# A change to a kernel

A Trainium2 kernel in raw Bass for eight cores. Each change is traced through the code before it is run; then its result is given, and at the end why.

## The inputs

From the reference program:

~~~python
kernel_name = 'mk_seq_postln_d1_jaxref_1024_76fb9e'
def setup_inputs(seed: int = 0):
    np.random.seed(seed)
    _w = jnp.asarray
    def _L0_attn_setup():
        import jax, jax.numpy as jnp
        import numpy as np
        N_HEADS = 16
        ROPE_BASE = 10000.0
        def _rope_tables(seq_len, d_head, dtype):
            inv_freq = 1.0 / ROPE_BASE ** (jnp.arange(0, d_head, 2, dtype=jnp.float32) / d_head)
            t = jnp.arange(seq_len, dtype=jnp.float32)
            freqs = t[:, None] * inv_freq[None, :]
            return (jnp.cos(freqs).astype(dtype), jnp.sin(freqs).astype(dtype))
        def _apply_rope(x, cos, sin):
            half = x.shape[-1] // 2
            x1, x2 = (x[..., :half], x[..., half:])
            return jnp.concatenate([x1 * cos - x2 * sin, x2 * cos + x1 * sin], axis=-1)
        key = jax.random.key(seed)
        k1, k2, k3 = jax.random.split(key, 3)
        d_model = 1024
        x = jax.random.normal(k1, (2, 2048, d_model), dtype=jnp.float32)
        w_qkv = jax.random.normal(k2, (d_model, 3 * d_model), dtype=jnp.float32) * d_model ** (-0.5)
        w_out = jax.random.normal(k3, (d_model, d_model), dtype=jnp.float32) * d_model ** (-0.5)
        return {'x': x, 'w_qkv': w_qkv, 'w_out': w_out}
    _L0_attn_in = _L0_attn_setup()
    def _L0_ffn_setup():
        import jax, jax.numpy as jnp
        import numpy as np
        HIDDEN = 1024
        INNER = 4096
        def _weight_quant(w):
            scale = 1.0 / jnp.clip(jnp.mean(jnp.abs(w)), 1e-05)
            wq = jnp.clip(jnp.round(w * scale), -1.0, 1.0) / scale
            return w + jax.lax.stop_gradient(wq - w)
        def _act_quant(x):
            scale = 127.0 / jnp.clip(jnp.max(jnp.abs(x), axis=-1, keepdims=True), 1e-05)
            xq = jnp.clip(jnp.round(x * scale), -128.0, 127.0) / scale
            return x + jax.lax.stop_gradient(xq - x)
        def _bitlinear(x, w):
            return jnp.einsum('bsi,oi->bso', _act_quant(x), _weight_quant(w))
        key = jax.random.key(seed)
        k0, k1, k2, k3 = jax.random.split(key, 4)
        x = jax.random.normal(k0, (4, 2048, HIDDEN), dtype=jnp.float32)
        w_gate = jax.random.normal(k1, (INNER, HIDDEN), dtype=jnp.float32) / np.sqrt(HIDDEN)
        w_up = jax.random.normal(k2, (INNER, HIDDEN), dtype=jnp.float32) / np.sqrt(HIDDEN)
        w_down = jax.random.normal(k3, (HIDDEN, INNER), dtype=jnp.float32) / np.sqrt(INNER)
        return {'x': x, 'w_gate': w_gate, 'w_up': w_up, 'w_down': w_down}
    _L0_ffn_in = _L0_ffn_setup()
    _d = {
        "L0_attn_x": _L0_attn_in["x"],
        "L0_attn_w_qkv": _L0_attn_in["w_qkv"],
        "L0_attn_w_out": _L0_attn_in["w_out"],
        "L0_ffn_w_gate": _L0_ffn_in["w_gate"],
        "L0_ffn_w_up": _L0_ffn_in["w_up"],
        "L0_ffn_w_down": _L0_ffn_in["w_down"],
    }
    _x0 = _d["L0_attn_x"]
    _d["L0_attn_x"] = jax.random.normal(jax.random.fold_in(jax.random.key(seed), 1), (8, 2048, 1024), dtype=_x0.dtype)
    del _x0
    return _d
~~~

## The kernel

This version passes the check below. Parts that the changes do not touch are left out, as marked.

~~~python
import contextlib
import numpy as np
import ml_dtypes
import concourse.bass as bass
import concourse.mybir as mybir
from concourse.bass_utils import run_bass_kernel_spmd
F32 = mybir.dt.float32
F16 = mybir.dt.float16
BF16 = mybir.dt.bfloat16
FP8 = mybir.dt.float8e4
AF = mybir.ActivationFunctionType
ALU = mybir.AluOpType
AXX = mybir.AxisListType.X
S = 2048
D = 1024
H = 16
DH = 64
NP = 8
INNER = 4096
NT = 16
NW = INNER * D
CSTAB = 25.0
UN = 2048
INV2PI = float(np.float32(1.0 / (2.0 * np.pi)))
TPI_HI = float(np.float32(2.0 * np.pi))
TPI_LO = float(np.float32(2.0 * np.pi - np.float64(np.float32(2.0 * np.pi))))
PI_CL = float(np.nextafter(np.float32(np.pi), np.float32(0.0)))
# ... lines 28 to 30 left out
CONST_VALS = [0.0, -CSTAB, 1e-5, RND16, -RND16]
NCST = 16
SB0 = 16512
SBEND = 229368
class Lane:
    def __init__(self, sem, embed):
        self.sem = sem
        self.embed = embed
        self.n = 0
        self.q = []
        self.seen = {}
    def need(self, after):
        want = []
        for tok in after:
            if tok is None:
                continue
            sem, val = tok
            if self.seen.get(sem.name, 0) >= val:
                continue
            self.seen[sem.name] = val
            want = [w for w in want if w[0].name != sem.name] + [tok]
        return want
    def do(self, fn, *after):
        self.n += 1
        self.q.append((fn, self.need(after), self.sem, 1))
        return (self.sem, self.n)
    def quiet(self, fn, *after):
        self.q.append((fn, self.need(after), None, 0))
    def dma(self, slot, out, in_, *after):
        slot.n += 16
        self.q.append((lambda e: e.dma_start(out=out, in_=in_),
                       self.need(after), slot.sem, 16))
        return (slot.sem, slot.n)
    def turn(self, slot, out, in_, *after):
        slot.n += 16
        self.q.append((lambda e: e.dma_start_transpose(out=out, in_=in_),
                       self.need(after), slot.sem, 16))
        return (slot.sem, slot.n)
    def emit(self, eng):
        for fn, want, sem, k in self.q:
            last = None
            if self.embed and want:
                last = want[-1]
                want = want[:-1]
# ... lines 75 to 82 left out
    def __init__(self, sem):
        self.sem = sem
        self.n = 0
    def tok(self):
        return (self.sem, self.n)
def build_program():
    nc = bass.Bass("TRN2", target_bir_lowering=False)
    d_x = nc.dram_tensor("x", [S, D], F32, kind="ExternalInput").ap()
    d_xu = nc.dram_tensor("xu", [8, 128, UN], F32, kind="ExternalInput").ap()
    d_wqk = nc.dram_tensor("wqk", [8, 128, UN], F32, kind="ExternalInput").ap()
    d_wv = nc.dram_tensor("wv", [4, 128, UN], F32, kind="ExternalInput").ap()
    d_wo = nc.dram_tensor("wo", [4, 128, UN], F32, kind="ExternalInput").ap()
    d_wg = nc.dram_tensor("wg", [16, 128, UN], F32, kind="ExternalInput").ap()
    d_wu = nc.dram_tensor("wu", [16, 128, UN], F32, kind="ExternalInput").ap()
    d_wd = nc.dram_tensor("wd", [16, 128, UN], F32, kind="ExternalInput").ap()
    d_cst = nc.dram_tensor("cst", [128, NCST], F32, kind="ExternalInput").ap()
    d_pos = nc.dram_tensor("pos", [128, 512], F32, kind="ExternalInput").ap()
    d_ones = nc.dram_tensor("ones", [128, 128], F32, kind="ExternalInput").ap()
    d_out = nc.dram_tensor("out", [S, D], F32, kind="ExternalOutput").ap()
    d_tern = [nc.dram_tensor(f"tern{m}", [128, 16 * UN], FP8, kind="Internal").ap()
              for m in range(2)]
    d_aor = nc.dram_tensor("aor", [NP, 128, S], BF16, kind="Internal").ap()
    d_hq = nc.dram_tensor("hqs", [NT, 128, INNER], F16, kind="Internal").ap()
    d_y1 = nc.dram_tensor("y1s", [NT, 128, D], F32, kind="Internal").ap()
    d_tab = nc.dram_tensor("tab", [3, 32, S], BF16, kind="Internal").ap()
    es = contextlib.ExitStack()
    with es:
        def sem(name):
            return es.enter_context(nc.semaphore(name))
        pe = Lane(sem("pe"), False)
        act = Lane(sem("act"), True)
        dve = Lane(sem("dve"), True)
        pool = Lane(sem("pool"), True)
        sp = Lane(sem("sp"), False)
        def slots(name, n):
            return [Slot(sem(f"{name}{i}")) for i in range(n)]
        place = {"n": 0}
        def at(name, off, shape, dt):
            place["n"] += 1
            size = int(np.prod(shape[1:])) * mybir.dt.size(dt)
            assert SB0 + off + size <= SBEND, (off, shape)
            t = nc.alloc_sbuf_tensor_at(f"{name}_{place['n']}", [shape[0], int(np.prod(shape[1:]))],
                                        dt, offset=SB0 + off)
            v = t[:]
            if len(shape) == 3:
                v = v.rearrange("p (a b) -> p a b", a=shape[1])
            if len(shape) == 4:
                v = v.rearrange("p (a b c) -> p a b c", a=shape[1], b=shape[2])
            return v
        K = 1024
        cst = at("cst", 0, [128, NCST], F32)
        ones = at("ones", 320, [128, 128], F32)
        part = at("part", 832, [128, 3, 16], F32)
        wsc = at("wsc", 1024, [128, 16], F32)
        tiny = at("tiny", 1088, [128, 64], F32)
        dsc = at("dsc", 64, [128, NT], F32)
        st2 = at("st2", 128, [128, 40], F32)
        st = at("st", 1344, [128, 180], F32)
        onesb = at("onesb", 2080, [128, 64], BF16)
        O = 2208
        o_xT = O
        o_V = o_xT + 32 * K
        o_QK = o_V + 32 * K
        o_cs = o_QK + 24 * K
        o_E = o_cs + 8 * K
        o_LR = o_E + 10 * K
        o_ao = o_LR + 8 * K
        o_wqk = o_ao + 2 * K
        o_swp = o_wqk + 8 * K
        o_pb = o_swp + 8 * K
        o_ring = o_pb + 16 * K
        xT = at("xT", o_xT, [128, 8, S], BF16)
        V = at("V", o_V, [128, NT, H * DH], BF16)
        QK = [[at("QK", o_QK + (2 * b + w) * 4 * K, [128, S], BF16) for w in range(2)] for b in range(3)]
        cosT = at("cosT", o_cs, [128, S], BF16)
        sinT = at("sinT", o_cs + 4 * K, [128, S], BF16)
        E = [at("E", o_E + i * 2 * K, [128, 2, 512], BF16) for i in range(5)]
        Lb = [at("Lb", o_LR + i * 2 * K, [128, 512], F32) for i in range(2)]
        Rb = [at("Rb", o_LR + (2 + i) * 2 * K, [128, 512], F32) for i in range(2)]
        ao = [at("ao", o_ao + i * K, [128, 512], BF16) for i in range(2)]
        wqk = [at("wqk", o_wqk + i * 4 * K, [128, 8, 256], BF16) for i in range(2)]
        swp = [at("swp", o_swp + i * 4 * K, [128, S], BF16) for i in range(2)]
        wv = at("wv", o_pb, [128, 8, 1024], BF16)
        cmp_ = [at("cmp", o_pb + i * 4 * K, [128, UN], FP8) for i in range(2)]
        f8o = [at("f8o", o_pb + 8 * K + i * 2 * K, [128, UN], FP8) for i in range(4)]
        NR = 7
        ring = [at("ring", o_ring + i * 8 * K, [128, UN], F32) for i in range(NR)]
        tb = [at("tb", o_E + i * 2 * K, [128, 512], F32) for i in range(8)]
        tbb = [at("tbb", o_E + (16 + i) * K, [128, 512], BF16) for i in range(3)]
        TG = at("TG", o_xT, [128, 8, 4096], FP8)
        TD = at("TD", o_V, [128, 32, 1024], FP8)
        TU = at("TU", o_ring, [128, 8, 4096], FP8)
        wo = at("wo", o_wqk, [128, 8, 1024], BF16)
        h = at("h", o_QK, [128, 8, 512], F32)
        y2 = [at("y2", o_QK + 16 * K, [128, 1024], F32)]
        xqT = [at("xqT", o_cs + i * 2 * K, [128, 8, 128], BF16) for i in range(2)]
        sg = [at("sg", o_cs + 4 * K + i * K, [128, 512], BF16) for i in range(2)]
        hq = at("hq", o_E, [128, 8, 512], F16)
        hqT = at("hqT", o_LR, [128, 32, 128], BF16)
        y1 = [at("y1", o_pb + i * 4 * K, [128, 1024], F32) for i in range(2)]
        yr = [at("yr", o_pb + (2 + i) * 4 * K, [128, 1024], F32) for i in range(2)]
        o_tail = o_ring + 32 * K
        xt = [at("xt", o_tail + i * 8 * K, [128, 1024], F32) for i in range(2)]
        aot = [at("aot", o_tail + 4 * K + i * 8 * K, [128, 8, 128], BF16) for i in range(2)]
        xq = [at("xq", o_tail + 6 * K, [128, 1024], F16)]
        xraw = at("xraw", o_tail + 14 * K, [128, 8, 128], F16)
        hraw = at("hraw", o_tail + 16 * K, [128, 32, 128], F16)
        dstg = [at("dstg", o_tail + 16 * K, [128, UN], F32), at("dstg", o_LR, [128, UN], F32)]
        dcmp = [at("dcmp", o_QK + 16 * K + i * 2 * K, [128, UN], FP8) for i in range(2)]
        def banks(name, n=1):
            return es.enter_context(nc.psum_tensor(name, [128, n * 512], F32))[:]
        SC = [banks(f"sc_{i}", 2) for i in range(2)]
        AV = [banks(f"av_{i}") for i in range(2)]
        SU = banks("su")
        PJ = banks("pj")
        G = [SC[0][:, i * 512:(i + 1) * 512] for i in range(2)]
        U = [SC[1][:, i * 512:(i + 1) * 512] for i in range(2)]
        DN = AV
        OP = PJ
        def c_(i):
            return cst[:, i:i + 1]
        for i, v in enumerate(CONST_VALS):
            nc.const_aps.register(F32, v, c_(3 + i))
        s_c = slots("sc", 4)
        t_cst = sp.dma(s_c[0], cst, d_cst)
        t_pos = sp.dma(s_c[1], tb[0], d_pos)
        t_one = sp.dma(s_c[3], ones, d_ones)
        s_ring = slots("rg", NR)
        free = [None] * NR
        pend = []
        def load(src, i):
            t = sp.dma(s_ring[i], ring[i], src, free[i])
            pend.append((i, t))
        def take():
            return pend.pop(0)
        src = [d_wqk[0], d_xu[0], d_xu[1]] + [d_wv[i] for i in range(4)]
        src += [d_xu[i] for i in range(2, 8)]
        kinds = ["qk", "x", "x"] + ["v"] * 4 + ["x"] * 6
        wsrc = [d_wg, d_wu, d_wd]
        NK = 4
# ... lines 223 to 232 left out
        rest = bg[npre:]
        per = -(-len(rest) // 7)
        for c in range(7):
            if c + 2 < 8:
                k = next(k for k in range(len(rest)) if rest[k][0] != "B" or rest[k][2] < 16 - NK)
                seq += rest[:k] + [("qk", c + 2)]
                seq += rest[k:per]
# ... lines 240 to 242 left out
        def kept(u):
            return u[0] == "B" and u[2] >= 16 - NK
        def src_of(u):
            if u[0] == "qk":
                return d_wqk[u[1]]
            return wsrc[u[1]][u[2]]
# ... lines 249 to 251 left out
        def top_up(i):
            if nload["n"] < len(allsrc):
                load(allsrc[nload["n"]], i)
                nload["n"] += 1
        for i in range(NR):
            top_up(i)
        f_hi, f_lo = c_(0), c_(1)
        a1 = dve.do(lambda e: e.tensor_scalar(tb[1], tb[0], f_hi, 0.0, ALU.mult, ALU.add), t_cst, t_pos)
        a2 = dve.do(lambda e: e.scalar_tensor_tensor(tb[2], tb[0], f_lo, tb[1], ALU.mult, ALU.add), a1)
        a3 = dve.do(lambda e: e.tensor_scalar(tb[3], tb[2], INV2PI, RND32, ALU.mult, ALU.add), a2)
        a4 = dve.do(lambda e: e.tensor_scalar(tb[4], tb[3], -RND32, 0.0, ALU.add, ALU.add), a3)
        a5 = dve.do(lambda e: e.scalar_tensor_tensor(tb[5], tb[4], -TPI_HI, tb[2], ALU.mult, ALU.add), a4)
        a6 = dve.do(lambda e: e.scalar_tensor_tensor(tb[6], tb[4], -TPI_LO, tb[5], ALU.mult, ALU.add), a5)
        a7 = dve.do(lambda e: e.tensor_scalar(tb[7], tb[6], PI_CL, -PI_CL, ALU.min, ALU.max), a6)
        b1 = act.do(lambda e: e.activation(tbb[0], tb[7], AF.Sin), a7)
        b2 = act.do(lambda e: e.activation(tbb[1], tb[7], AF.Sin, scale=-1.0), a7)
        b3 = act.do(lambda e: e.activation(tb[1], tb[7], AF.Sin, scale=0.5), a7)
        a8 = dve.do(lambda e: e.tensor_tensor(tb[3], tb[1], tb[1], ALU.mult), b3)
        a9 = dve.do(lambda e: e.tensor_scalar(tbb[2], tb[3], -2.0, 1.0, ALU.mult, ALU.add), a8)
        s_t = slots("tb", 2)
        for k, tk in ((1, b2), (0, b1), (2, a9)):
            for q in range(4):
                pool.dma(s_t[0], d_tab[k][:, q * 512:(q + 1) * 512],
                         tbb[k][q * 32:(q + 1) * 32, :], tk)
        tt = s_t[0].tok()
        for b in range(4):
            pool.dma(s_t[1], cosT[b * 32:(b + 1) * 32, :], d_tab[2], tt)
            pool.dma(s_t[1], sinT[b * 32:(b + 1) * 32, :], d_tab[0 if b % 2 else 1], tt)
        t_tab = s_t[1].tok()
        t_tabw = s_t[0].tok()
        t_onb = pool.do(lambda e: e.memset(onesb, 1.0))
        alt = {"n": 0}
        def cast(dst, i, tk, *after):
            srcap = ring[i]
            if len(dst.shape) == 3:
                srcap = srcap.rearrange("p (a b) -> p a b", a=dst.shape[1])
            alt["n"] += 1
            if alt["n"] > 7 or (alt["n"] > 2 and alt["n"] % 2 == 1):
                t = dve.do(lambda e: e.tensor_copy(dst, srcap), tk, *after)
            else:
                t = act.do(lambda e: e.activation(dst, srcap, AF.Copy), tk, *after)
            free[i] = t
            top_up(i)
            return t
# ... lines 296 to 319 left out
        def proj_group(c, w, nb, bk="pj"):
            B = PJ if bk == "pj" else SU
# ... lines 322 to 349 left out
        def rope(c, w, t2):
            X, W = QK[c % 3][w], swp[w]
            def swap(bs):
                for b in bs:
                    o = b ^ 1
                    pool.dma(s_sw[w], W[b * 32:(b + 1) * 32, :], X[o * 32:(o + 1) * 32, :], t2, swp_free[w])
                if bs[0]:
                    later(11 if c else 5, lambda: finish(s_sw[w].tok()))
            def finish(ts):
                r1 = dve.do(lambda e: e.tensor_tensor(W, W, sinT, ALU.mult), ts, t_tab)
                r2 = dve.do(lambda e: e.tensor_tensor(X, X, cosT, ALU.mult))
                r3 = dve.do(lambda e: e.tensor_tensor(X, X, W, ALU.add), r1, r2)
                swp_free[w] = r3
                t_rope[(c, w)] = r3
# ... lines 364 to 367 left out
        def later(n, fn):
            todo.append((clock["n"] + n, fn))
        def tick():
            clock["n"] += 1
            due = [f for d, f in todo if d <= clock["n"]]
            todo[:] = [(d, f) for d, f in todo if d > clock["n"]]
            for f in due:
                f()
        def flush():
            while todo:
                tick()
        def pair_proj(c):
            out = []
            for w in (1, 0):
                for nb in range(4):
                    out += proj_group(c, w, nb)
            return out
        t_part = [None] * 3
        thr_due = []
        def run_thr():
            while thr_due:
                m = thr_due.pop(0)
                if t_thr[m] is None:
                    thresholds(m)
# ... lines 392 to 400 left out
        def bg_item():
# ... lines 402 to 411 left out
            if kind == "A":
                t = dve.do(lambda e: e.tensor_reduce(part[:, m, n:n + 1], ring[i], AXX, ALU.add,
                                                     apply_absolute_value=True), tk)
                t_part[m] = t
                if n >= 16 - NK and m < 2:
                    hold[(m, n)] = (i, t)
                else:
# ... lines 419 to 423 left out
            while t_thr[m] is None:
                if len(fill) % 8 == 0:
                    if m not in thr_due:
                        thr_due.append(m)
# ... lines 428 to 433 left out
            rs = wsc[:, m * 4:m * 4 + 1]
            t1 = dve.do(lambda e: e.tensor_scalar(cmp_[k], ring[i], rs, F8_STEP, ALU.mult, ALU.min, saturate=False),
                        tk, t_thr[m], cmp_free[k], t_wvdone["t"])
            t2 = dve.do(lambda e: e.tensor_scalar(f8o[k4], cmp_[k], -F8_STEP, 1.0 / F8_STEP,
                                                  ALU.max, ALU.mult, saturate=False),
                        t1, f8tok[k4])
            cmp_free[k] = t2
# ... lines 441 to 444 left out
            def store():
                sp.dma(slot, d_tern[m][:, n * UN:(n + 1) * UN], f8o[k4], t2)
                top_up(i)
            later(2, store)
        def thresholds(m):
            a = dve.do(lambda e: e.tensor_reduce(tiny[:, m:m + 1], part[:, m, :], AXX, ALU.add), t_part[m])
            t = pe.do(lambda e: e.matmul(PJ[:, 0:1], ones, tiny[:, m:m + 1], start=True, stop=True),
                      a, t_one, pj_free["pj"])
            me = wsc[:, m * 4 + 2:m * 4 + 3]
            t1 = dve.do(lambda e: e.tensor_scalar(me, PJ[:, 0:1], 1.0 / NW, 1e-5, ALU.mult, ALU.max), t)
            pj_free["pj"] = t1
            t2 = dve.do(lambda e: e.reciprocal(tiny[:, 8 + m:9 + m], me), t1)
            t_thr[m] = dve.do(lambda e: e.tensor_scalar(wsc[:, m * 4:m * 4 + 1], tiny[:, 8 + m:9 + m], F8_STEP, None,
                                                        ALU.mult), t2)
        VB = [SC[i // 2][:, (i % 2) * 512:(i % 2 + 1) * 512] for i in range(4)]
        vb_free = [None] * 4
        vn = 0
        bgacc = 0.0
        t_V = {}
        for nb in range(4):
            for pb in ((0,), (1,), (2, 3), ())[nb]:
# ... lines 466 to 468 left out
            for hf in range(2):
                for tq in range(4 * nb, 4 * nb + 4):
                    b = vn % 4
                    vn += 1
                    for kc in range(8):
# ... lines 474 to 481 left out
                        else:
                            t = pe.do(fn)
                    dst = V[:, tq, hf * 512:(hf + 1) * 512]
                    sv = VB[b]
                    vb_free[b] = act.do(lambda e, dst=dst, sv=sv: e.activation(dst, sv, AF.Copy), t)
                    t_V[(tq, hf)] = vb_free[b]
                    if nb >= 1:
                        bgacc += (npre + 1) / 24.0
                        if bgacc >= 1:
                            bgacc -= 1
                            bg_item()
                    tick()
            t_wvdone["t"] = t
        SC = [t.rearrange("p (a b) -> p a b", a=2) for t in SC]
        LAG = 3
        NE = 5
        steps = [(c, j, kc) for c in range(NP) for j in range(4) for kc in range(4 * j + 3)]
        def parts_of(s):
            c, j, kc = steps[s]
            if kc == 4 * j + 2:
                return [(kc, 256, 0), (kc + 1, 384, 256)]
            lo = max(0, kc - 4 * j) * 128
            return [(kc, lo, lo)]
        nstep = len(steps)
        t_exp = {}
        t_av = {}
        t_E = {}
        av_free = [None, None]
        su_free = pj_free["su"]
        r_free = [None, None]
        s_ao = slots("ao", 2)
        ao_last = [None, None]
        ao_tok = {}
        nfill = 0.0
        for c in range(1, NP):
            fill += pair_proj(c)
        bgdone = 0.0
        bgrate = len(seq) / float(nstep - 52)
        blk = {"n": 0}
        t_lastsc = None
        def scores(s):
            c, j, kc = steps[s]
            Q, Kt = QK[c % 3]
            out = SC[s % 2]
            toks = [t_rope[(c, 0)], t_rope[(c, 1)], t_exp.get(s - 2)]
            if s < 2:
                toks += [vb_free[2 * s], vb_free[2 * s + 1]]
            ps = parts_of(s)
            for k, lo, at_ in ps:
                for hh in range(2):
                    p0 = hh * 64
                    fn = lambda e, p0=p0, hh=hh, k=k, lo=lo, at_=at_: e.matmul(
                        out[:, hh, at_:at_ + 512 - lo], Kt[p0:p0 + 64, k * 128:(k + 1) * 128],
                        Q[p0:p0 + 64, j * 512 + lo:(j + 1) * 512], start=True, stop=True)
                    if hh == 1 and k == ps[-1][0]:
                        t = pe.do(fn)
                    else:
                        pe.quiet(fn, *toks)
                        toks = []
            Et = E[s % NE]
            more = [t_av.get(s - NE)]
            if s < NE:
                more += [t_tabw]
            a, z = ps[0][2], ps[-1][2] + 512 - ps[-1][1]
            t2 = act.do(lambda e: e.activation(Et[:, :, a:z], out[:, :, a:z], AF.Exp,
                                               bias=c_(4), scale=0.125), t, *more)
            t_exp[s] = t2
            if len(ps) == 2:
                tri = Et.rearrange("p a (b q) -> p a b q", q=256)[:, :, :, 0:128]
                t2 = pool.do(lambda e: e.affine_select(tri, tri, [[0, 2], [0, 2], [1, 128]], ALU.is_ge, 0.0,
                                                       base=0, channel_multiplier=-1), t2)
            elif kc >= 4 * j:
                tri = Et[:, :, a:a + 128]
                t2 = pool.do(lambda e: e.affine_select(tri, tri, [[0, 2], [1, 128]], ALU.is_ge, 0.0,
                                                       base=0, channel_multiplier=-1), t2)
            t_E[s] = t2
            return t
        def attend(s):
            c, j, kc = steps[s]
            n = 4 * c + j
            sp_ = kc == 4 * j + 2
            todo_ = [(0, s)] if kc == 0 else [(0, s), (1, s - 1), (1, s)] if kc == 1 else [(0, s), (1, s)]
            for what, q in todo_:
                ps = parts_of(q)
                for k, lo, at_ in ps:
                    for hh in range(2):
                        dst = (AV[n % 2], SU)[what][hh * 64:(hh + 1) * 64, lo:512]
                        w = (V[:, k, (2 * c + hh) * 64:(2 * c + hh + 1) * 64], onesb)[what]
                        end = sp_ and q == s and k == ps[-1][0]
                        fn = lambda e, hh=hh, w=w, dst=dst, q=q, k=k, lo=lo, at_=at_, end=end: e.matmul(
                            dst, w, E[q % NE][:, hh, at_:at_ + 512 - lo], start=k == 0, stop=end)
                        toks = []
                        if what == 0 and hh == 0:
                            toks = [t_E[s], t_V[(k, c // 4)], t_onb]
                            if k == 0:
                                toks += [av_free[n % 2]]
                        if what == 1 and hh == 0 and k == 0:
                            toks = [su_free]
                        if what == 1 and hh == 1 and k == ps[-1][0]:
                            t_av[q] = pe.do(fn)
                        else:
                            pe.quiet(fn, *toks)
            if sp_:
                finish_block(c, j, n, t_av[s])
        def finish_block(c, j, n, t):
            nonlocal su_free
            p = n % 2
            more = [t_tabw] if n < 2 else []
            e1 = act.do(lambda e: e.activation(Lb[p], SU, AF.Ln), t, *more)
            su_free = e1
            e2 = act.do(lambda e: e.activation(Rb[p], Lb[p], AF.Exp, scale=-1.0), e1, r_free[p])
            def norm():
                o = ao[p]
                n2 = dve.do(lambda e: e.tensor_tensor(o, AV[p], Rb[p], ALU.mult), e2, ao_last[p], *more)
                r_free[p] = n2
                av_free[p] = n2
                def store():
                    ao_tok[(c, j)] = ao_last[p] = sp.dma(s_ao[p], d_aor[c][:, j * 512:(j + 1) * 512], o, n2)
                later(2, store)
            later(4 if c < NP - 1 else 2, norm)
        s_w = slots("w2", 8)
        t_w = [[None] * 4, [None] * 4]
        def load_w(m, dst, cells, q, *after):
            n = cells // 4
            t_w[m][q] = sp.dma(s_w[4 * m + q], dst[:, n * q:n * (q + 1), :],
                                 d_tern[m][:, q * 8192:(q + 1) * 8192].rearrange(
                                     "p (a b) -> p a b", a=n), *after, *t_tern[m])
        s_in = slots("in", 4)
        s_out = slots("ot", 2)
        aot_free = [None, None]
        xt_free = [None, None]
        t_in = {}
        def load_tile(t):
            p = t % 2
            a = sp.dma(s_in[p], aot[p], d_aor.rearrange("c p s -> p c s")[:, :, t * 128:(t + 1) * 128],
                      aot_free[p], *[ao_tok[(c, t // 4)] for c in range(NP)])
            b = sp.dma(s_in[2 + p], xt[p], d_x[t * 128:(t + 1) * 128, :], xt_free[p])
            t_in[t] = (a, b)
        op_free = None
        s_xr = Slot(sem("xr"))
        s_hr = slots("hr", 4)
        xraw_free = [None]
        hraw_free = [None] * 4
        t_xraw = {}
        t_hraw = {}
        g_free = [None, None]
        u_free = [None, None]
        dn_free = [None, None]
        sg_free = [None, None]
        h_free = [None] * 8
        hq_free = [None] * 8
        xq_free = None
        xqT_free = [None, None]
        y1_free = [[], []]
        yr_free = [None, None]
        s_y1 = slots("y1", 2)
        s_yr = slots("yr", 2)
# ... lines 639 to 642 left out
        LAGD = 4
        gmean, umean, dmean = wsc[:, 2:3], wsc[:, 6:7], wsc[:, 10:11]
        def col(t, i):
            k = (t % 5) * 36 + i
            return st[:, k:k + 1]
        def cols(t, i, n):
            k = (t % 5) * 36 + i
            return st[:, k:k + n]
# ... lines 651 to 657 left out
        t_hqs = {}
        bank_free = {}
        def cols2(t, i, n):
            k = (t % 2) * 20 + i
            return st2[:, k:k + n]
# ... lines 663 to 665 left out
        def outproj(t, hf, cs=range(8)):
# ... lines 667 to 669 left out
            for c in cs:
                fn = lambda e, c=c: e.matmul(OP, aot[p][:, c, :], wo[:, c, hf * 512:(hf + 1) * 512],
                                             start=(c == 0), stop=(c == 7))
                if c == 0:
# ... lines 674 to 685 left out
            if hf == 1:
                aot_free[p] = tm
                xt_free[p] = a
                if t + 2 < NT:
                    load_tile(t + 2)
                tk1[t] = dve.do(lambda e: e.bn_aggr(cols(t, 12, 2), cols(t, 0, 12)), b)
        def norm1(t, mode):
            y = y1[t % 2]
            def rstd():
                if mode == "early":
                    a = act.do(lambda e: e.activation(col(t, 14), col(t, 13), AF.Ln, bias=c_(5)), tk1[t])
                    return act.do(lambda e: e.activation(col(t, 15), col(t, 14), AF.Exp, scale=-0.5), a)
                a = act.do(lambda e: e.activation(col(t, 14), col(t, 13), AF.Sqrt, bias=c_(5)), tk1[t])
                return dve.do(lambda e: e.reciprocal(col(t, 15), col(t, 14)), a)
            def scale(b):
                c = dve.do(lambda e: e.tensor_scalar(y, y, col(t, 12), col(t, 15), ALU.subtract, ALU.mult), b)
                t_y1s[t] = sp.dma(s_y1[t % 2], d_y1[t], y, c)
                d = dve.do(lambda e: e.tensor_reduce(col(t, 16), y, AXX, ALU.max, apply_absolute_value=True), c)
                f = dve.do(lambda e: e.tensor_scalar(col(t, 17), col(t, 16), 1e-5, 1.0 / 127.0,
                                                     ALU.max, ALU.mult), d)
                g = dve.do(lambda e: e.reciprocal(col(t, 18), col(t, 17)), f)
                dve.do(lambda e: e.tensor_tensor(col(t, 19), col(t, 17), gmean, ALU.mult))
                t_hs[t] = dve.do(lambda e: e.tensor_tensor(col(t, 20), col(t, 17), umean, ALU.mult))
                return g
            def quant(g):
                t_xq[t] = act.do(lambda e: e.activation(xq[0], y, AF.Identity, bias=c_(6), scale=col(t, 18)),
                                 g, xq_free)
                y1_free[t % 2] = [t_y1s[t], t_xq[t]]
                xturn(t)
# ... lines 715 to 725 left out
        def xturn(t):
            nonlocal xq_free
            xq_free = t_xraw[t] = sp.turn(s_xr, xraw, xq[0], t_xq[t], xraw_free[0])
        def xtrans(t):
            o = xqT[t % 2].rearrange("p a b -> p (a b)")
            t_xqT[t] = dve.do(lambda e: e.tensor_scalar(o, xraw.rearrange("p a b -> p (a b)"), -RND16, None, ALU.add),
                              t_xraw[t], xqT_free[t % 2])
            xraw_free[0] = t_xqT[t]
        def gateup(t, n):
            b = n % 2
            x_ = xqT[t % 2]
            for dst, W, wt in ((G[b], TG, t_w[0][n // 2]), (U[b], TU, t_w[1][n // 2])):
                fr = g_free[b] if dst is G[b] else u_free[b]
                for kc in range(8):
                    fn = lambda e, kc=kc, dst=dst, W=W: e.matmul(
                        dst, x_[:, kc, :], W[:, n, kc * 512:(kc + 1) * 512],
                        start=(kc == 0), stop=(kc == 7))
# ... lines 743 to 780 left out
        def hturn(t, g):
            t_hraw[g] = sp.turn(s_hr[g], hraw[:, g * 8:(g + 1) * 8, :], d_hq[t][:, g * 1024:(g + 1) * 1024],
                                t_hs_[(t, g)], hraw_free[g])
        def yload(t):
            t_yr[t] = sp.dma(s_yr[t % 2], yr[t % 2], d_y1[t], t_y1s[t], yr_free[t % 2])
        def htrans(t, g):
            o = hqT[:, g * 8:(g + 1) * 8, :].rearrange("p a b -> p (a b)")
            r = hraw[:, g * 8:(g + 1) * 8, :].rearrange("p a b -> p (a b)")
            t_hqT[g] = dve.do(lambda e: e.tensor_scalar(o, r, -RND16, None, ALU.add), t_hraw[g], t_dn.get(g))
            hraw_free[g] = t_hqT[g]
            if t + 1 < NT:
                hturn(t + 1, g)
# ... lines 793 to 817 left out
        def evac(t, banks_, tm):
            y = yr[t % 2]
            o = y2[0]
            for hf in range(2):
                sl = slice(hf * 512, (hf + 1) * 512)
                a = dve.do(lambda e, sl=sl, hf=hf: e.scalar_tensor_tensor(
                    o[:, sl], banks_[hf], dsc[:, t:t + 1], y[:, sl], ALU.mult, ALU.add),
                    tm[hf], t_yr[t], s_out[0].tok())
                bank_free[id(banks_[hf])] = a
                b = dve.do(lambda e, sl=sl, hf=hf: e.bn_stats(cols2(t, 6 * hf, 6), o[:, sl]), a)
            yr_free[t % 2] = a
            t_stat[t] = dve.do(lambda e: e.bn_aggr(cols2(t, 12, 2), cols2(t, 0, 12)), b)
        def norm2(t):
            o = y2[0]
            a = act.do(lambda e: e.activation(cols2(t, 14, 1), cols2(t, 13, 1), AF.Sqrt, bias=c_(5)), t_stat[t])
            b = dve.do(lambda e: e.reciprocal(cols2(t, 15, 1), cols2(t, 14, 1)), a)
            for hf in range(2):
                sl = slice(hf * 512, (hf + 1) * 512)
                c = dve.do(lambda e, sl=sl: e.tensor_scalar(o[:, sl], o[:, sl], cols2(t, 12, 1), cols2(t, 15, 1),
                                                            ALU.subtract, ALU.mult), b)
                sp.dma(s_out[0], d_out[t * 128:(t + 1) * 128, sl], o[:, sl], c)
        s_ds = slots("ds", 2)
        t_ds = {}
# ... lines 841 to 844 left out
        def dload(i):
            t_ds[i] = sp.dma(s_ds[i % 2], dstg[i % 2], d_wd[i], ds_free[i % 2])
        def dunit(i, step):
            k = i % 2
            if step == 0:
                rs = wsc[:, 8:9]
                t_op[i] = dve.do(lambda e: e.tensor_scalar(dcmp[k], dstg[k], rs, F8_STEP, ALU.mult, ALU.min,
                                                           saturate=False), t_ds[i], t_thr[2], dcmp_free[k])
                ds_free[k] = t_op[i]
                if i + 2 < 16:
                    dload(i + 2)
            else:
                o = TD[:, 2 * i:2 * i + 2, :].rearrange("p a b -> p (a b)")
                t_td[i] = dcmp_free[k] = dve.do(lambda e: e.tensor_scalar(o, dcmp[k], -F8_STEP, 1.0 / F8_STEP,
                                                                          ALU.max, ALU.mult, saturate=False),
                                                t_op[i], end1[0])
        stage = {"tg": 0, "tu": 0, "wo": 0, "in": 0}
        wo_in = []
        def tu(q):
            load_w(1, TU, 8, q, free[q])
        def put_wo(q):
            i, tk = wo_in[q]
            t_wo.append(dve.do(lambda e: e.tensor_copy(wo[:, 2 * q:2 * q + 2, :],
                                                       ring[i].rearrange("p (a b) -> p a b", a=2)),
                               tk, *wqk_free, *swp_free))
            free[i] = t_wo[-1]
            if i < 4:
                tu(i)
        def last_pair(s):
            nonlocal op_free, xq_free
            if not stage["tg"] and not fill:
                stage["tg"] = 1
                for q in range(4):
                    later(1 + 4 * q, lambda q=q: load_w(0, TG, 8, q, wqk_free[(NP - 1) % 2]))
            if not stage["tu"] and not seq and t_thr[2] is not None:
                stage["tu"] = 1
                wo_in.extend(take() for q in range(4))
                held = [i for i, tk in wo_in]
                for n, q in enumerate(q for q in range(4) if q not in held):
                    later(2 + 3 * n, lambda q=q: tu(q))
            if stage["tu"] and not stage["wo"] and all((NP - 1, w) in t_rope for w in range(2)):
                stage["wo"] = 1
                for q in range(4):
                    later(1 + q, lambda q=q: put_wo(q))
            if stage["wo"] and not stage["in"] and len(t_wo) == 4 and (NP - 1, 0) in ao_tok:
                stage["in"] = 1
                xt_free[:] = [free[4], free[5]]
                aot_free[:] = [free[4], free[5]]
                xq_free = free[4]
                xraw_free[0] = free[5]
# ... lines 895 to 911 left out
        for s in range(nstep + LAG):
            if s < nstep:
                c, j, kc = steps[s]
                if j == 0 and kc == 0:
                    while not all((c, w) in t_rope for w in range(2)):
                        if fill and len(fill) > 64 * (NP - 1 - c):
                            fill.pop(0)()
                        tick()
# ... lines 920 to 922 left out
                nfill += 2.7 if c == 0 else 1.78
                while fill and nfill >= 1:
                    if s == skip:
                        break
                    nfill -= 1
                    fill.pop(0)()
                    if len(fill) % 8 == 0:
                        skip = s + 1
                        break
                if len(fill) % 8 == 0:
                    run_thr()
            if s >= LAG:
                attend(s - LAG)
            tick()
            if c >= NP - 2:
                last_pair(s)
            bgdone += bgrate
            while seq and bgdone >= 1:
                bgdone -= 1
                bg_item()
        end1 = [(pe.sem, pe.n), (act.sem, act.n)]
        flush()
        assert 0 in t_xqT and 1 in t_xq
        ds_free[1] = r_free[1]
        g_free[:] = [t_exp[nstep - 2]] * 2
        u_free[:] = [t_exp[nstep - 1]] * 2
        bank_free[id(DN[0])], bank_free[id(DN[1])] = av_free
        dload(0)
        dload(1)
        for t in range(NT + LAGD):
            td = t - LAGD
            if t < NT:
                if t + 2 < NT:
                    outproj(t + 2, 0)
                if t == LAGD - 1:
                    pass
                if td >= 0:
                    yload(td)
                for n in range(8):
                    if 0 < t <= LAGD and n in (1, 2, 3):
                        hquant(t - 1, [n])
                    gateup(t, n)
                    if parts and n < 2:
                        parts.pop(0)()
                    if t < LAGD:
                        dunit(4 * t + n // 2, n % 2)
                    if n == 1 and t + 2 < NT:
                        outproj(t + 2, 1)
                    if td >= 0 and n % 2 == 0:
                        htrans(td, n // 2)
                    if n == 3 and td >= 1:
                        norm2(td - 1)
                    if n == 5 and t + 1 < NT:
                        xtrans(t + 1)
                    if n == 7 and t + 2 < NT:
                        norm1(t + 2, "apart" if t < LAGD else "whole")
                if t == LAGD - 1:
# ... lines 980 to 983 left out
                if td >= 0:
                    tm = down(td, DN)
                    if t + 1 < NT:
                        evac(td, DN, tm)
                    else:
                        held = (td, DN, tm)
            else:
                B = DN if (t - NT) % 2 else G
                if t == NT:
                    bank_free[id(G[0])], bank_free[id(G[1])] = g_free
                yload(td)
                for g in range(4):
# ... lines 996 to 1004 left out
        def _(e):
            sp.emit(e)
            for sl in s_out:
                if sl.n:
                    e.wait_ge(sl.sem, sl.n)
        @block.tensor
        def _(e):
            pe.emit(e)
        @block.scalar
        def _(e):
            act.emit(e)
        @block.vector
        def _(e):
            dve.emit(e)
        @block.gpsimd
        def _(e):
            pool.emit(e)
    return nc
def _units(w, cols):
    kk, nn = w.shape
    per = UN // cols
    a = w.reshape(kk // 128 // per, per, 128, nn // cols, cols)
    a = a.transpose(3, 0, 2, 1, 4).reshape(-1, 128, UN)
    return np.ascontiguousarray(a)
def kernel(L0_attn_x, L0_attn_w_qkv, L0_attn_w_out, L0_ffn_w_gate, L0_ffn_w_up,
           L0_ffn_w_down):
    x = np.ascontiguousarray(np.asarray(L0_attn_x, dtype=np.float32))
    wqkv = np.asarray(L0_attn_w_qkv, dtype=np.float32)
    wout = np.asarray(L0_attn_w_out, dtype=np.float32)
    wgT = np.asarray(L0_ffn_w_gate, dtype=np.float32).T
    wuT = np.asarray(L0_ffn_w_up, dtype=np.float32).T
    wdT = np.asarray(L0_ffn_w_down, dtype=np.float32).T
    q = wqkv[:, 0:1024].reshape(8, 128, 8, 128)
    k = wqkv[:, 1024:2048].reshape(8, 128, 8, 128)
    qk = np.stack([q, k], axis=3)
    wqk_u = np.ascontiguousarray(qk.transpose(2, 1, 0, 3, 4).reshape(8, 128, UN))
    wv_u = _units(wqkv[:, 2048:3072], 512)
    wo_u = _units(wout, 1024)
    wg_u = _units(wgT, 512)
    wu_u = _units(wuT, 512)
    wd_u = _units(wdT, 1024)
    if64 = 1.0 / (10000.0 ** (np.arange(0, DH, 2, dtype=np.float64) / DH))
    fr = np.tile(if64, 4)
    hi = fr.astype(np.float32)
    lo = (fr - hi.astype(np.float64)).astype(np.float32)
    cst = np.zeros((128, NCST), dtype=np.float32)
    cst[:, 0] = hi
    cst[:, 1] = lo
    for i, v in enumerate(CONST_VALS):
        cst[:, 3 + i] = v
    pos = np.repeat(np.arange(S, dtype=np.float32).reshape(4, 512), 32, axis=0)
    ones = np.ones((128, 128), dtype=np.float32)
    nc = build_program()
    in_maps = []
    for b in range(8):
        in_maps.append({
            "x": np.ascontiguousarray(x[b]), "xu": _units(x[b].T, 512),
            "wqk": wqk_u, "wv": wv_u, "wo": wo_u, "wg": wg_u, "wu": wu_u, "wd": wd_u,
            "cst": cst, "pos": np.ascontiguousarray(pos), "ones": ones,
        })
# ... lines 1065 to 1067 left out
~~~

## The check

Each version is built for the chip and then run in the instruction-level simulator with its race detector on. The run must end, and the outputs must be finite and agree with the reference within bounds. A version can fail by a data race, a semaphore race, a deadlock, NaN or inf, wrong values, a read of memory that it has not written, or a refusal by the build. The simulator fills memory that was never written with NaN and refuses most reads of bytes that still belong to an earlier tile.

## Change 1, to the kernel above

~~~diff
--- before.py
+++ after.py
@@ -138,7 +138,7 @@
         dsc = at("dsc", 64, [128, NT], F32)
         st2 = at("st2", 128, [128, 40], F32)
         st = at("st", 1344, [128, 180], F32)
-        onesb = at("onesb", 2080, [128, 64], BF16)
+        onesb = at("onesb", 2080, [128, 32], BF16)
         O = 2208
         o_xT = O
         o_V = o_xT + 32 * K
@@ -156,9 +156,10 @@
         QK = [[at("QK", o_QK + (2 * b + w) * 4 * K, [128, S], BF16) for w in range(2)] for b in range(3)]
         cosT = at("cosT", o_cs, [128, S], BF16)
         sinT = at("sinT", o_cs + 4 * K, [128, S], BF16)
-        E = [at("E", o_E + i * 2 * K, [128, 2, 512], BF16) for i in range(5)]
-        Lb = [at("Lb", o_LR + i * 2 * K, [128, 512], F32) for i in range(2)]
-        Rb = [at("Rb", o_LR + (2 + i) * 2 * K, [128, 512], F32) for i in range(2)]
+        EZ = at("E", o_E, [128, 6, 1024], BF16)
+        E = [EZ[:, i, :].rearrange("p (a b) -> p a b", a=2) for i in range(5)]
+        Lb = [at("Lb", o_E + (12 + i) * K, [128, 256], F32) for i in range(2)]
+        Rb = [at("Rb", o_E + (14 + i) * K, [128, 256], F32) for i in range(2)]
         ao = [at("ao", o_ao + i * K, [128, 512], BF16) for i in range(2)]
         wqk = [at("wqk", o_wqk + i * 4 * K, [128, 8, 256], BF16) for i in range(2)]
         swp = [at("swp", o_swp + i * 4 * K, [128, S], BF16) for i in range(2)]
@@ -503,6 +504,7 @@
             lo = max(0, kc - 4 * j) * 128
             return [(kc, lo, lo)]
         nstep = len(steps)
+        t_zero = pool.do(lambda e: e.memset(EZ[:, 5, :], 0.0), t_tabw, t_tab)
         t_exp = {}
         t_av = {}
         t_E = {}
@@ -564,20 +566,41 @@
             for what, q in todo_:
                 ps = parts_of(q)
                 for k, lo, at_ in ps:
-                    for hh in range(2):
-                        dst = (AV[n % 2], SU)[what][hh * 64:(hh + 1) * 64, lo:512]
-                        w = (V[:, k, (2 * c + hh) * 64:(2 * c + hh + 1) * 64], onesb)[what]
-                        end = sp_ and q == s and k == ps[-1][0]
-                        fn = lambda e, hh=hh, w=w, dst=dst, q=q, k=k, lo=lo, at_=at_, end=end: e.matmul(
-                            dst, w, E[q % NE][:, hh, at_:at_ + 512 - lo], start=k == 0, stop=end)
+                    strips = []
+                    for d in (range(2) if what == 0 else (0,)):
+                        for par in range(2):
+                            bs = [b for b in (par, par + 2) if b * 128 >= lo]
+                            strips += [(d, par, hh, bs) for hh in range(2) if bs]
+                    for i, (d, par, hh, bs) in enumerate(strips):
+                        r = 32 * (2 * par + hh)
+                        O = AV[n % 2][r:r + 32, d * 256:(d + 1) * 256] if what == 0 else SU[r:r + 32, 0:256]
+                        src_ = E[q % NE][:, hh, :]
+                        if len(bs) == 2:
+                            O = O.rearrange("p (b i) -> p b i", b=2)
+                            src_ = src_.rearrange("p (b o i) -> p b o i", b=2, o=2)[:, :, par, :]
+                            assert at_ == lo
+                        else:
+                            O = O[:, 128 * (bs[0] // 2):128 * (bs[0] // 2) + 128]
+                            a = bs[0] * 128 - lo + at_
+                            src_ = src_[:, a:a + 128]
+                        if k == 0 and what == 0 and d == 0:
+                            z = q % NE
+                            O = AV[n % 2][r:r + 32, :].rearrange("p (d b i) -> p d b i", d=2, b=2)
+                            src_ = EZ[:, z:6:5 - z, hh * 512:(hh + 1) * 512].rearrange(
+                                "p d (b o i) -> p d b o i", b=2, o=2)[:, :, :, par, :]
+                        v = (2 * c + hh) * 64 + d * 32
+                        w = (V[:, k, v:v + 32], onesb)[what]
+                        end = k == 4 * j + 2 + par and (d == 1 or what == 1)
+                        fn = lambda e, w=w, O=O, src_=src_, k=k, d=d, end=end: e.matmul(
+                            O, w, src_, start=k == 0 and d == 0, stop=end)
                         toks = []
-                        if what == 0 and hh == 0:
-                            toks = [t_E[s], t_V[(k, c // 4)], t_onb]
+                        if what == 0 and i == 0:
+                            toks = [t_E[s], t_V[(k, c // 4)], t_onb, t_zero]
                             if k == 0:
                                 toks += [av_free[n % 2]]
-                        if what == 1 and hh == 0 and k == 0:
+                        if what == 1 and i == 0 and k == 0:
                             toks = [su_free]
-                        if what == 1 and hh == 1 and k == ps[-1][0]:
+                        if what == 1 and i == len(strips) - 1 and k == ps[-1][0]:
                             t_av[q] = pe.do(fn)
                         else:
                             pe.quiet(fn, *toks)
@@ -587,12 +610,15 @@
             nonlocal su_free
             p = n % 2
             more = [t_tabw] if n < 2 else []
-            e1 = act.do(lambda e: e.activation(Lb[p], SU, AF.Ln), t, *more)
+            e1 = act.do(lambda e: e.activation(Lb[p], SU[:, 0:256], AF.Ln), t, *more)
             su_free = e1
             e2 = act.do(lambda e: e.activation(Rb[p], Lb[p], AF.Exp, scale=-1.0), e1, r_free[p])
             def norm():
                 o = ao[p]
-                n2 = dve.do(lambda e: e.tensor_tensor(o, AV[p], Rb[p], ALU.mult), e2, ao_last[p], *more)
+                two = lambda ap: ap.rearrange("p (d q) -> p d q", d=2)
+                n2 = dve.do(lambda e: e.tensor_tensor(two(o), two(AV[p]),
+                                                      Rb[p].unsqueeze(1).broadcast_to([128, 2, 256]),
+                                                      ALU.mult), e2, ao_last[p], *more)
                 r_free[p] = n2
                 av_free[p] = n2
                 def store():
@@ -613,8 +639,11 @@
         t_in = {}
         def load_tile(t):
             p = t % 2
-            a = sp.dma(s_in[p], aot[p], d_aor.rearrange("c p s -> p c s")[:, :, t * 128:(t + 1) * 128],
-                      aot_free[p], *[ao_tok[(c, t // 4)] for c in range(NP)])
+            r, q0 = 64 * (t % 2), t // 4 * 512 + t % 4 // 2 * 128
+            for d in range(2):
+                a = sp.dma(s_in[p], aot[p][64 * d:64 * d + 64], d_aor.rearrange("c p s -> p c s")[
+                    r:r + 64, :, q0 + 256 * d:q0 + 256 * d + 128],
+                           aot_free[p], *[ao_tok[(c, t // 4)] for c in range(NP)])
             b = sp.dma(s_in[2 + p], xt[p], d_x[t * 128:(t + 1) * 128, :], xt_free[p])
             t_in[t] = (a, b)
         op_free = None
@@ -1039,7 +1068,7 @@
     qk = np.stack([q, k], axis=3)
     wqk_u = np.ascontiguousarray(qk.transpose(2, 1, 0, 3, 4).reshape(8, 128, UN))
     wv_u = _units(wqkv[:, 2048:3072], 512)
-    wo_u = _units(wout, 1024)
+    wo_u = _units(wout.reshape(8, 2, 2, 32, 1024).transpose(0, 2, 1, 3, 4).reshape(1024, 1024), 1024)
     wg_u = _units(wgT, 512)
     wu_u = _units(wuT, 512)
     wd_u = _units(wdT, 1024)
~~~

### Trace

1. Hunks in order.
- `onesb` shrinks to [128, 32].
- `EZ` [128, 6, 1024] bf16 at `o_E` covers 0–12K; `E[i]` are views of cells 0–4. `Lb` sits at 12K and 13K, `Rb` at 14K and 15K, each [128, 256] fp32.
- `t_zero`: Pool memset of `EZ[:, 5, :]` (10–12K) after `t_tabw`, `t_tab`.
- `attend`: AV and SU matmuls become 32-partition strips; new `start`, `stop`, tokens.
- `finish_block`: Ln reads `SU[:, 0:256]`; `norm` broadcasts `Rb`.
- `load_tile`: two DMAs on `s_in[p]`.
- Host: rows of `wout` permuted.

2. Space. `o_LR = o_E + 10K`, `o_ao = o_E + 18K`; the new tensors end at 16K. No offsets move.

3. Aliases at setup. `tb[i]` covers 2i K, so `EZ` cell 5 is `tb[5]`, `Lb` is `tb[6]`, `Rb` is `tb[7]`. Is the memset ordered after a6, the last reader of `tb[5]`? `t_tabw` counts all twelve table DMAs; those wait on b2, b1, a9, which follow a7, which waits on a6. Closed. `tb[7]` is read by b1–b3, all upstream of `t_tabw`; e1 carries `t_tabw` for n<2 and e2 waits on e1. The first reads of cell 5 wait on `t_zero` through the first strip's tokens. The exps read and write `E` as before under `t_tabw`.

4. Aliases in phase 2. `hq` at `o_E` covers 0–8K; `hqT` and `dstg[1]` cover 10–18K, which includes cell 5, `Lb`, `Rb`. `dload(1)` waits on `ds_free[1] = r_free[1]`, the n2 of block n=31. That n2 waits on e2(31), which follows e1(31), which follows the last PE matmul, so cell 5 reads and all Ln/Exp accesses are covered. `Rb[0]` is read by n2(30), earlier on the same `dve` semaphore. Closed by `ds_free[1] = r_free[1]`.

5. Layout. Partition r = 32(2par+hh), column d·256 + b·128 + i holds head hh, dims d·32.., query block 2b+par. `src_` split `(b o i)` with o=par picks blocks par and par+2. Consistent. SU columns 0:256 hold sums in the same (b, i) order, so broadcasting `Rb` over d is right.

6. Strips by hand, j=0.
- kc=0, lo=0: both bs have length 2. The d=0 strips are overridden: O is all 512 columns of the quadrant as (d, b, i). Source `EZ[:, z:6:5-z, ...]`: z=0 gives cells 0,5; z=4 step 1 gives 4,5; z=3 step 2 gives 3,5; z=2 step 3 gives 2,5; z=1 step 4 gives 1,5. Always count 2; 512 columns in total, one bank. The d=1 half is written with zeros and `start=True`. The d=1 strips then accumulate with `start=False` on set bits. The Trainium skill, PSUM — Partial Sum Buffer, states that a first matmul clears bits over the bank only in the quadrants it writes, so the four strips do not disturb each other.
- kc=1, lo=128: par 0 gives bs=[2], O columns 128:256 within d, a=256; par 1 gives [1,3], `at_ == lo`. Block 1 at columns 128:256 was written by this step's exp (a=128).
- kc=2: parts (2,256,0), (3,384,256). k=2: par 0 [2], a=0; par 1 [3], a=128. k=3: par 1 only, a=384−384+256=256, range 256:384, inside z=384. Every read column was written.
- For j≥1 the diagonal steps repeat this; kc<4j has lo=0 and full strips. For j≥1, kc=4j+2 parts use k=4j+2, 4j+3.

7. `stop`. `end = k == 4j+2+par and (d == 1 or what == 1)`. Par 0's last matmul in a quadrant: k=4j+2, d=1. Par 1's: k=4j+3, d=1. One stop per quadrant, on the last write. For SU at kc=1 the deferred (1, s−1) has k=0 with `start=True`, 256 columns, before (1, s). SU's stop comes at k=4j+2 or 4j+3, last as well. SU also serves `proj_group` early on; its lines are left out, and `su_free` handling is unchanged.

8. Tokens. `t_av[q]`: the last strip of what=1 on the last part; at k=4j+3 strips has 2 entries, i=1 is `pe.do`. At kc=0 no `t_av` is set until kc=1 issues (1, s−1), as before. The AV reads of `E[q]` precede that matmul, and the Trainium skill, TensorE: Matmul & The Clock Gate, states matmuls start and finish in program order, so one increment covers them. `av_free` and `su_free` sit on the first strip of k=0. The `pe` count per step is unchanged.

9. Tile positions. Outputs start at partitions 0, 32, 64, 96 with M=32, K=128: column tiles at legal positions. All share row group 0, so same-bank writes from different column tiles on disjoint partitions are permitted; no row-tile conflict. The moving operand has three free dims (d, b, i) with steps 5−z cells (up to 5120 elements), 256, 1, under the 16-bit limit; with the partition dim it is four-dimensional. The output (d, b, i) is contiguous. Whether the builder caps the moving operand's free dims the Trainium skill does not say beyond the 4-D layout; three fits it.

10. `norm`. One PSUM input (`AV[p]`), one SBUF input with a zero step over d. All 512 columns on all 128 partitions of AV were written. `SU[:, 0:256]` is fully written. e1 writing `Lb[p]` against e2(n−2) reading it is the same-engine pattern, ordered through `t`: block n's SU matmuls wait on `su_free` = e1(n−1), an `act` count above e2(n−2). Finite sums, finite Ln.

11. `load_tile`. Tile t within block j=t//4 is query block t%4: par = t%2, b = t%4//2. r = 64·par takes rows (hh, 32). t=0: r=0, q0=0, columns 0 and 256. t=7: r=64, q0=512+128=640, columns 640 and 896. t=15: q0=1664, last column 2048. `aot` partition = 64d + 32hh + dim. The token `a` is the second DMA's, value 32 per tile, the full count of both; the next pair on that slot waits on `aot_free[p]`, set after the reading matmuls. No partial count is waited on.

12. Host. Row order of `wout` is (c, hh, d, 32); transposing to (c, d, hh, 32) matches `aot`. V column `(2c+hh)·64 + d·32` agrees.

13. Pool neighbours. The memset waits on `t_tab`, produced by DMAs earlier on Pool's queue; no cycle. Later `affine_select`s touch cells 0–4 only. `t_onb` and `t_zero` share the `pool` semaphore; `need` keeps the larger one.

14. Weighing. No fault follows from the printed lines. The riskiest new access is the zero cell read and the `start=False` d=1 accumulation, closed by `t_zero` in the first strip's tokens and by the full-width `start=True` matmul at k=0. Residual risk lies in the builder accepting the stepped three-dim operand. The forecast is a pass.

Verdict before the run: it passes the check (chance of passing: 72 in 100).

### Result

The version passed the check. It also gave the right result on a Trainium2 chip.

## Why change 1 passed

A near version failed with a data race:

~~~text
PsumBankConflict: PSUM bank conflict (core 0): DVE READ(av) and the earlier PE WRITE(av) both use PSUM bank 4, partitions 0-31, and nothing orders them: the earlier instruction is PE instruction #471 and engine DVE is only synchronized with PE instructions through #408.
Prior Instruction I-1547 :  PE Matmult out=[dt.float32@av_set+256:[[1024, 32], [1, 256]]] in=[dt.bfloat16@E_21_63_set:[[1024, 128], [256, 2], [1, 128]], dt.bfloat16@V_11_53_set+3072:[[16384, 128], [1, 32]]] start_tensor_calc=False stop_tensor_calc=False tile_size=(128, 32) tile_position=(0, 0) 
[cut]
~~~

From that version to this one (the hunks that bear on the fault; 3 others are left out):

~~~diff
--- before.py
+++ after.py
@@ -193,11 +194,10 @@
             return es.enter_context(nc.psum_tensor(name, [128, n * 512], F32))[:]
         SC = [banks(f"sc_{i}", 2) for i in range(2)]
-        av2 = banks("av", 2)
-        AV = av2.rearrange("p (d b q) -> p d b q", d=2, b=2)
+        AV = [banks(f"av_{i}") for i in range(2)]
         SU = banks("su")
         PJ = banks("pj")
         G = [SC[0][:, i * 512:(i + 1) * 512] for i in range(2)]
         U = [SC[1][:, i * 512:(i + 1) * 512] for i in range(2)]
-        DN = [av2[:, i * 512:(i + 1) * 512] for i in range(2)]
+        DN = AV
         OP = PJ
         def c_(i):
@@ -573,5 +574,5 @@
                     for i, (d, par, hh, bs) in enumerate(strips):
                         r = 32 * (2 * par + hh)
-                        O = AV[r:r + 32, d, n % 2, :] if what == 0 else SU[r:r + 32, 0:256]
+                        O = AV[n % 2][r:r + 32, d * 256:(d + 1) * 256] if what == 0 else SU[r:r + 32, 0:256]
                         src_ = E[q % NE][:, hh, :]
                         if len(bs) == 2:
@@ -583,12 +584,17 @@
                             a = bs[0] * 128 - lo + at_
                             src_ = src_[:, a:a + 128]
+                        if k == 0 and what == 0 and d == 0:
+                            z = q % NE
+                            O = AV[n % 2][r:r + 32, :].rearrange("p (d b i) -> p d b i", d=2, b=2)
+                            src_ = EZ[:, z:6:5 - z, hh * 512:(hh + 1) * 512].rearrange(
+                                "p d (b o i) -> p d b o i", b=2, o=2)[:, :, :, par, :]
                         v = (2 * c + hh) * 64 + d * 32
                         w = (V[:, k, v:v + 32], onesb)[what]
-                        end = k == 4 * j + 2 + par
-                        fn = lambda e, w=w, O=O, src_=src_, k=k, end=end: e.matmul(
-                            O, w, src_, start=k == 0, stop=end)
+                        end = k == 4 * j + 2 + par and (d == 1 or what == 1)
+                        fn = lambda e, w=w, O=O, src_=src_, k=k, d=d, end=end: e.matmul(
+                            O, w, src_, start=k == 0 and d == 0, stop=end)
                         toks = []
                         if what == 0 and i == 0:
-                            toks = [t_E[s], t_V[(k, c // 4)], t_onb]
+                            toks = [t_E[s], t_V[(k, c // 4)], t_onb, t_zero]
                             if k == 0:
                                 toks += [av_free[n % 2]]
@@ -611,5 +617,5 @@
                 o = ao[p]
                 two = lambda ap: ap.rearrange("p (d q) -> p d q", d=2)
-                n2 = dve.do(lambda e: e.tensor_tensor(two(o), AV[:, :, p, :],
+                n2 = dve.do(lambda e: e.tensor_tensor(two(o), two(AV[p]),
                                                       Rb[p].unsqueeze(1).broadcast_to([128, 2, 256]),
                                                       ALU.mult), e2, ao_last[p], *more)
~~~

The exposed place is `norm`'s DVE read of `AV[p]`, issued by `later(4 ...)` while PE already accumulates the next block.

The near version's `AV[r:r + 32, d, n % 2, :]` made d the bank and block parity a column half, so `AV[:, :, p, :]` read both banks that the next block was writing. The prior instruction fits: `av_set+256` is d=0, parity 1, and `V_11_53_set+3072` is k=3, c=0, so block n=1 or n=3. `E_21` is `E[1]`, the buffer of step 6, which is k=3 of n=1; for n=3 it would be `E[4]`. The DVE read is `norm` of block 0, since every later `norm` waits for a PE count past block 1. `av_free[n % 2]` guards only the same parity. The message and the Trainium skill, PSUM — Partial Sum Buffer, agree on the deciding rule: two engines on one bank and quadrant collide even at disjoint columns.

Here `AV = [banks(f"av_{i}") for i in range(2)]` with `AV[n % 2][r:r + 32, d * 256:(d + 1) * 256]` gives each parity its own bank. The read follows block n through `e2`, and block n+2 waits on `av_free[n % 2]`.

Both d halves now share a bank and quadrant, where by that page a second start would clear the first half's bits. `start=k == 0 and d == 0` issues one start, 512 columns wide, zero-filling d=1 after `t_zero`.

The trace in hindsight. Step 6 (one start per quadrant, zero-filled d=1 half) and step 8 (`av_free` on the first k=0 strip) carried the pass. No step tested `norm`'s read against block n+1's writes, the near version's failure; step 14 ranked the zero cell riskiest.

Step 2's "No offsets move" holds only for the `o_` bases, not for the tensors: from `o_E`, `Lb[0]` goes 10K to 12K, `Lb[1]` 12K to 13K, `Rb[1]` 16K to 15K. Step 3 used the new offsets, but its exps only write `E`; they read `SC`. Step 9's "All share row group 0" is also wrong: with K=128 each strip spans all four row groups, so the strips share one row tile, as `tile_size=(128, 32) tile_position=(0, 0)` shows for the near version.

Step 4's `ds_free[1]` is the direct wait of `dstg[1]` only; the first writes of `hq` rest partly on left-out lines, as does step 7's `proj_group` use of SU. The build and the chip run settle step 9's doubt about the three-dim moving operand.

To carry over. When a change repacks a double-buffered PSUM accumulator, check that the copy DVE reads and the copy PE is filling lie in different banks or quadrants, not merely different columns, and that groups open at once in a bank and quadrant get no more than one start.
